# A change to a kernel

A Trainium2 kernel in raw Bass. Each change is traced through the code before it is run; then its result is given, and at the end why.

## The inputs

From the reference program:

~~~python
kernel_name = 'mk_prb_d1_jaxref_r8_68b791'
~~~

The reference program's inputs, by name, type and shape:

~~~text
L0_attn_x: float32 [8, 512, 256]
L0_attn_Wq: float32 [16, 256, 16]
L0_attn_bq: float32 [16, 16]
L0_attn_Wk: float32 [16, 256, 16]
L0_attn_bk: float32 [16, 16]
L0_attn_Wv: float32 [16, 256, 16]
L0_attn_bv: float32 [16, 16]
L0_attn_Wo: float32 [256, 256]
L0_attn_bo: float32 [256]
L0_ffn_gate_weight: float32 [64, 256]
L0_ffn_inv_mapping: int32 [8, 8]
L0_ffn_mask_up_W: float32 [8, 256, 8]
L0_ffn_gate_W: float32 [8, 176, 256]
L0_ffn_gate_qa: float32 [8, 8, 8, 256]
L0_ffn_gate_qb: float32 [8, 8, 176, 8]
L0_ffn_gate_scale: float32 [8, 176]
L0_ffn_up_W: float32 [8, 176, 256]
L0_ffn_up_qa: float32 [8, 8, 8, 256]
L0_ffn_up_qb: float32 [8, 8, 176, 8]
L0_ffn_up_scale: float32 [8, 176]
L0_ffn_down_W: float32 [8, 256, 176]
L0_ffn_down_qa: float32 [8, 8, 8, 176]
L0_ffn_down_qb: float32 [8, 8, 256, 8]
L0_ffn_down_scale: float32 [8, 256]
L0_ffn_sh_gate_W: float32 [352, 256]
L0_ffn_sh_up_W: float32 [352, 256]
L0_ffn_sh_down_W: float32 [256, 352]
~~~

## The kernel

This version passes the check below. Parts that the changes do not touch are left out, as marked.

~~~python
from contextlib import ExitStack
import numpy as np
import concourse.bass as bass
from concourse import mybir
F32 = mybir.dt.float32
F32R = mybir.dt.float32r
BF16 = mybir.dt.bfloat16
I32 = mybir.dt.int32
ALU = mybir.AluOpType
ACT = mybir.ActivationFunctionType
AX = mybir.AxisListType.X
ds = bass.ds
P = 128
C = 256
KC = C // P
B, TT = 8, 512
T = B * TT
BLK = TT // P
NBLK = T // P
H, D = 16, 16
HQ = 4
NQ = H // HQ
NQUAD = B * NQ
E, F, K, R, TOPK = 64, 8, 8, 8, 6
I = 176
# ... lines 26 to 28 left out
SCALE = float(D) ** -0.5
# ... lines 30 to 37 left out
SW = E + F
SG = KC * 6 * P
SD = 3 * C
# ... lines 41 to 48 stand in the diff
P_W = 1280
def wait_first(eng, passed, sem, value):
    eng.wait_ge(sem, value)
    eng.sem_inc(passed, 1)
# ... lines 53 to 56 left out
def project(nc, a, g):
    with ExitStack() as ctx:
        sb = lambda n, s, d: ctx.enter_context(nc.sbuf_tensor(n, s, d))
        psum = lambda n, s, d: ctx.enter_context(nc.psum_tensor(n, s, d))
        sem = lambda n: ctx.enter_context(nc.semaphore(n))
# ... lines 62 to 70 left out
        vt = [sb(f"v_tok{s}", [P, BLK, H, 32], F32) for s in range(2)]
        qf = [sb(f"qk_f{j}", [P, TT], F32) for j in range(4)]
        rest = [sb(f"qk_rest{j}", [P, TT], F32) for j in range(4)]
        qs = [sb(f"qk_split{s}", [P, 4, 3, TT], BF16) for s in range(2)]
# ... lines 75 to 80 left out
        qkv_kept = [sem(f"qkv_kept{s}") for s in range(2)]
        stats, aggregated, eps_added, root, rooted, normed = map(sem, "stats aggregated eps_added root rooted normed".split())
        turned, x_rounded, x_rest = map(sem, "x_turned x_rounded x_rest".split())
        groups, evacuated = sem("groups_done"), sem("groups_evacuated")
# ... lines 85 to 96 stand in the diff
                sp.sem_inc(logits_kept, 1)
                sp.sem_inc(v_turned, 2)
                sp.sem_inc(v_kept, 1)
                sp.sem_inc(rest1, 4)
                sp.sem_inc(part3, 4)
                sp.dma_start(xin[0][:], a["x"][0].rearrange("(b p) c -> p b c", p=P)).then_inc(x_in[0], 16)
                sp.dma_start(pw, a["pw"]).then_inc(pw_in, 16)
                for dst, src in g["consts"] + [(causal, a["causal"])]:
                    sp.dma_start(dst, src).then_inc(const_in, 16)
                sp.dma_start(xin[1][:], a["x"][1].rearrange("(b p) c -> p b c", p=P)).then_inc(x_in[1], 16)
                sp.dma_start(g["shared"][:], a["shared"][:, 0:SG + SD]).then_inc(g["shared_in"], 16)
                def tile(t, s, more):
                    if more:
                        sp.wait_ge(turned, t + 1)
                        sp.dma_start(xin[s][:], a["x"][ds(t + 2, 1)].rearrange("o (b p) c -> p (o b) c", p=P)).then_inc(x_in[s], 16)
                    sp.wait_ge(v_kept, 2 * t + 3)
# ... lines 113 to 126 stand in the diff
                    nc.vector.memset(vt[s][:, :, :, D:D + 1], 1.0)
                    nc.vector.memset(vt[s][:, :, :, D + 1:32], 0.0)
                def norm(t, i, s):
# ... lines 130 to 132 left out
                    for b in range(BLK):
                        wait_first(dve, passed, stats, BLK * t + b + 1)
# ... lines 135 to 144 left out
                def x_low(t, s):
                    dve.wait_ge(x_rounded, t + 1)
                    tok = ds(t * TT, TT)
                    nc.vector.tensor_tensor(g["x_lo"][:, :, tok], tp[:], g["x_hi"][:, :, tok].bitcast(F32), ALU.subtract).then_inc(x_rest, 1)
                def split(t, s, j):
                    dve.wait_ge(evacuated, EV_TILE * t + EV_TILE + EV[3 + j])
                    dve.wait_ge(part3, 4 * t + j + 1)
                    nc.vector.tensor_tensor(rest[j][:], qf[j][:], qs[s][:, j, 0], ALU.subtract).then_inc(rest1, 1)
                    dve.wait_ge(rest1, 4 * t + j + 5)
                    nc.vector.tensor_copy(qs[s][:, j, 1], rest[j][:]).then_inc(part2, 1)
                def tile(t, i, s, more):
                    if more:
# ... lines 157 to 163 stand in the diff
                                              vp[:].rearrange("p b (h d) -> p b h d", d=D)).then_inc(v_kept, 1)
                    split(t, s, 0)
                    split(t, s, 1)
# ... lines 167 to 183 left out
            def _(pool):
                with pool.Fori(0, B // 2) as i:
                    for s in range(2):
                        for j in range(4):
                            pool.wait_ge(part2, 8 * i + 4 * s + j + 1)
                            nc.gpsimd.tensor_tensor(qs[s][:, j, 2], rest[j][:], qs[s][:, j, 1], ALU.subtract).then_inc(part3, 1)
            @block.scalar
            def _(act):
                def x_high(t, i, s):
                    wait_first(act, passed, turned, t + 1)
                    nc.scalar.activation(g["x_hi"][:, :, ds(t * TT, TT)], tp[:], ACT.Copy).then_inc(x_rounded, 1)
# ... lines 195 to 197 left out
                def evacuate(t, i, s, n):
# ... lines 199 to 203 left out
                    elif n <= 2:
                        act.wait_ge(v_turned, 2 * t + n)
                        nc.scalar.activation(vf[n - 1][:], bank[:], ACT.Identity, bias=g["bias"][:, n:n + 1]).then_inc(evacuated, 1)
# ... lines 207 to 213 stand in the diff
                    if more:
                        take_root(t + 1, 1 - s)
                    for n in range(5):
# ... lines 217 to 231 left out
            def _(pe):
# ... lines 233 to 239 left out
                def group(t, s, n):
# ... lines 241 to 254 left out
                def tile(t, s, more):
# ... lines 256 to 259 left out
                    wait_first(pe, passed, logits_kept, t + 1)
# ... lines 261 to 279 left out
def reached(eng, sem, value):
    if not isinstance(value, int) or value > 0:
        eng.wait_ge(sem, value)
def route_and_share(nc, a, g):
    with ExitStack() as ctx:
        sb = lambda n, s, d: ctx.enter_context(nc.sbuf_tensor(n, s, d))
        psum = lambda n, s, d: ctx.enter_context(nc.psum_tensor(n, s, d))
        sem = lambda n: ctx.enter_context(nc.semaphore(n))
# ... lines 288 to 308 left out
        exped, exped2, dense_turned, dense_copied, picked, soft_turned, soft_copied, soft_rounded, soft_split = map(
            sem, "sm_exped se_exped dense_turned dense_copied picked soft_turned soft_copied soft_rounded soft_split".split())
        passed = sem("route_passed")
# ... lines 312 to 333 left out
        with nc.Block() as block:
            @block.sync
            def _(sp):
                def load_y(t, s):
                    sp.dma_start(g["y"][:, :, tokens(t)], a["x_t"].rearrange("(c p) t -> p c t", p=P)[:, :, tokens(t)]).then_inc(y_in[s], 16)
                def keep(t, s):
                    wait_first(sp, passed, soft_copied, t + 1)
                    sp.dma_start(g["sw_scr"][:, tokens(t)], sw_t[s][:]).then_inc(kept[s], 16)
                    wait_first(sp, passed, soft_split, t + 1)
                    for part, src in enumerate((sw_hi, sw_lo, sw_hi)):
                        sp.dma_start(g["cat_scr"][:, part * K:(part + 1) * K, tokens(t)], src[s][:].bitcast(F32)).then_inc(kept[s], 16)
                for s in range(2):
                    sp.sem_inc(kept[s], 64)
                sp.sem_inc(soft_rounded, 1)
                sp.sem_inc(soft_turned, 1)
# ... lines 349 to 351 left out
                def tile(t, s, first):
                    if not first:
                        keep(t - 1, 1 - s)
                        wait_first(sp, passed, added, t)
# ... lines 356 to 362 left out
            def _(dve):
# ... lines 364 to 371 left out
                def softmax_b(t):
                    base = N1 * t
                    wait_first(dve, passed, exped, t + 1)
# ... lines 375 to 379 left out
                    wait_first(dve, passed, first_half, base + 5)
# ... lines 381 to 383 left out
                    wait_first(dve, passed, first_half, base + 6)
                    nc.vector.memset(top[:, :, TOPK:8], -1.0).then_inc(first_half, 1)
                    wait_first(dve, passed, first_half, base + 7)
# ... lines 387 to 392 left out
                def experts_a(t):
# ... lines 394 to 397 left out
                    wait_first(dve, passed, second_half, base + 1)
# ... lines 399 to 402 left out
                    wait_first(dve, passed, second_half, base + 3)
# ... lines 404 to 406 left out
                def experts_b(t):
                    base = N2 * t
                    wait_first(dve, passed, exped2, t + 1)
# ... lines 410 to 420 left out
                def gate(t, s, j):
                    dve.wait_ge(gated, 3 * t + j + 1)
                    slot = slot_of(s, j)
                    nc.vector.tensor_tensor(sg[slot][:], sg[slot][:], gu[slot][1][:], ALU.mult).then_inc(product, 1)
                def loaded(t, s):
                    return 8 * (t + s)
                def add(t, s, count):
                    dve.wait_ge(summed, t + 1)
                    dve.wait_ge(y_in[s], count)
# ... lines 430 to 459 left out
            def _(act):
                def silu(t, s, j):
                    slot = slot_of(s, j)
                    act.wait_ge(gate_up, 3 * t + j + 1)
                    reached(act, h_ready, 3 * t + j - 1)
                    nc.scalar.activation(sg[slot][:], gu[slot][0][:], ACT.Silu).then_inc(gated, 1)
# ... lines 466 to 479 left out
                def tile(t, s, first):
                    silu(t, s, 0)
                    act.wait_ge(first_half, N1 * t + 2)
                    nc.scalar.activation(work[:], work[:], ACT.Exp).then_inc(exped, 1)
# ... lines 484 to 510 left out
            def _(pe):
                def gates(t, s, j, first):
                    slot = slot_of(s, j)
# ... lines 514 to 537 left out
                def turn_dense(t, first):
                    if not first:
                        pe.wait_ge(soft_rounded, t)
                    wait_first(pe, passed, first_half, N1 * t + N1)
                    turn(dense, E).then_inc(dense_turned, 1)
                def turn_soft(t, following):
                    pe.wait_ge(dense_copied, following)
                    wait_first(pe, passed, second_half, N2 * t + N2)
                    turn(soft, SW).then_inc(soft_turned, 1)
                def pick_entries(t):
                    wait_first(pe, passed, dense_copied, t + 1)
# ... lines 549 to 570 left out
    def expert(e, ws, first=False, last=False):
        for t in range(B):
            tile(e, t, ws, first and t == 0, last)
    expert(0, 0, first=True)
# ... lines 575 to 578 left out
def experts(nc, a, g):
    with ExitStack() as ctx:
        sb = lambda n, s, d: ctx.enter_context(nc.sbuf_tensor(n, s, d))
        psum = lambda n, s, d: ctx.enter_context(nc.psum_tensor(n, s, d))
        sem = lambda n: ctx.enter_context(nc.semaphore(n))
# ... lines 584 to 593 left out
        gu_ps = [psum(f"expert_gu{m}", [P, TT], F32) for m in range(3)]
# ... lines 595 to 600 left out
        PIECES = [slice(0, 4 * P), slice(4 * P, WX), slice(WX, WX + WS), slice(WX + WS, WX + WS + 3 * P), slice(WX + WS + 3 * P, WE)]
# ... lines 602 to 615 left out
        lo = lambda sl: slice(sl.start + WE, sl.stop + WE)
        IRP = 64
        HALVES = ((0, slice(0, P)), (1, slice(0, IR)))
        q_st = [sb(f"q_stack{s}", [P, HQ, TT], BF16) for s in range(2)]
        k_st = [sb(f"k_stack{s}", [P, HQ, TT], BF16) for s in range(2)]
        v_st = sb("v_stack", [P, BLK, HQ * 32], F32)
        mx = sb("row_max", [P, HQ * BLK], F32)
        mrest = sb("row_max_rest", [P, HQ * BLK], F32)
        mparts = sb("row_max_parts", [P, 3, HQ * BLK], BF16)
        m_t = sb("row_max_t", [3 * HQ * BLK, P], BF16)
        prob = sb("prob", [P, HQ, P_W], F32)
        y_out = sb("y_out", [P, TT], F32)
        ma_ps = psum("max_ps", [P, TT], F32)
        s_ps = psum("score_ps", [P, TT], F32)
        y_ps = psum("y_ps", [P, TT], F32)
        qk_in = [sem(f"qk_in{s}") for s in range(2)]
# ... lines 632 to 644 stand in the diff
                def load_wrep(n, e, t):
                    s, tok = t % 2, slice(t * TT, (t + 1) * TT)
                    reached(sp, weighted2, n - 1)
                    for half in range(2):
                        sp.dma_start(wrep[s][half * 64:half * 64 + 64], g["sw_scr"][ds(e * K, K), tok].unsqueeze(1).broadcast_to([K, R, TT])).then_inc(wrep_in[s], 16)
                def load_cat(n, e, t):
                    reached(sp, gu_done, 3 * n - 2)
                    sp.dma_start(cat[0:3 * K].bitcast(F32), g["cat_scr"][ds(e, 1), :, t * TT:(t + 1) * TT].rearrange("o k t -> (o k) t")).then_inc(cat_in, 16)
                def load_srep(n, e, t):
                    reached(sp, scaled, 2 * n)
                    sp.dma_start(srep[:], g["sw_scr"][ds(e + E, 1), t * TT:(t + 1) * TT].to_broadcast([P, TT])).then_inc(srep_in, 16)
                def load_piece(f, p):
                    slot = p % 2
                    reached(sp, piece_split, NP * f + (p - 1 if p >= 2 else 0))
                    if p == 2:
                        wait_first(sp, passed, cat_mm, f + 1)
                    src = a["experts"][ds(f, 1), :, PIECES[p]].rearrange("e p n -> (e p) n")
                    sp.dma_start(raw[slot][:, 0:src.shape[1]], src).then_inc(raw_in[slot], 16)
                def load_mask(f):
                    reached(sp, piece_scaled, 2 * f)
                    sp.dma_start(aux[:, 0:WM], a["experts"][ds(f, 1), :, WE:WE + WM].rearrange("e p n -> (e p) n")).then_inc(aux_in, 16)
                def load_scales(f, p):
# ... lines 667 to 671 left out
                    sp.dma_start(aux[:, 0:cols.stop - cols.start], a["scales"][ds(f, 1), cols].to_broadcast([P, cols.stop - cols.start])).then_inc(aux_in, 16)
                def load_weights(f, t):
# ... lines 674 to 680 left out
                        load_piece(f, 3)
                    elif t == 5:
                        load_scales(f, 4)
# ... lines 684 to 694 stand in the diff
                    sp.dma_start(g["y_scr"][ds(b, 1), q].rearrange("o p t -> (o p) t"), y_out[:]).then_inc(y_kept, 16)
                def step(e, t, ws, first, last):
                    n, q = 8 * e + t, t // 2
                    quad = 4 * e + q
                    more = not (last and t == B - 1)
                    following = (n + 1, e, t + 1) if t < B - 1 else (n + 1, e + 1, 0)
                    if t % 2 == 0:
                        sp.wait_ge(m_copied, quad + 1)
                        sp.dma_start(q_st[q % 2][KS:KM].rearrange("j h t -> j (h t)").rearrange("j (n t) -> j n t", t=P), m_t[:]).then_inc(m_in, 16)
                        if not first:
                            wait_first(sp, passed, y_copied, quad)
                            if t == 0:
                                keep_y(e - 1, NQ - 1)
                            else:
                                keep_y(e, q - 1)
                            load_v(e, q)
                    if more:
# ... lines 712 to 718 stand in the diff
                            load_qk(e + 1, q - 2)
                    if more:
# ... lines 721 to 735 left out
                keep_y(B - 1, NQ - 1)
                sp.wait_ge(y_kept, 16 * NQUAD)
            @block.vector
            def _(dve):
# ... lines 740 to 742 left out
                for s in range(2):
                    last_set = nc.vector.memset(k_st[s][KS:KM], 1.0)
                last_set.then_inc(zeroed, 1)
                def weight(n, e, t):
                    s = t % 2
# ... lines 748 to 756 stand in the diff
                    dve.wait_ge(out_done, 2 * n + c + 1)
                    v = g["y"][:, c, t * TT:(t + 1) * TT]
                    nc.vector.tensor_tensor(v, out_ps[:], v, ALU.add).then_inc(added, 1)
                def finish_cat(f, ws):
                    dve.wait_ge(cat_rounded, f + 1)
                    v = w[ws][:, 2 * WE:WALL]
# ... lines 763 to 768 left out
                def maximum(quad, x):
                    wd = (x % BLK + 1) * P
                    wait_first(dve, passed, row_scored, NBLOCK * quad + x + 1)
                    nc.vector.tensor_tensor_reduce(out=ma_ps[:, 0:wd], in0=ma_ps[:, 0:wd], in1=g["causal_bf"][:, TT - wd:TT],
                                                   scale=1.0, scalar=NEG, op0=ALU.add, op1=ALU.max,
                                                   accum_out=mx[:, x:x + 1]).then_inc(maxed, 1)
                def split_max(quad):
                    dve.wait_ge(maxed, NBLOCK * quad + NBLOCK)
                    reached(dve, m_turned, quad)
                    nc.vector.tensor_scalar(mparts[:, 0], mx[:], -1.0, None, ALU.mult).then_inc(m_part, 1)
                    dve.wait_ge(m_part, 4 * quad + 1)
                    nc.vector.scalar_tensor_tensor(mrest[:], mx[:], -1.0, mparts[:, 0], ALU.mult, ALU.subtract).then_inc(m_part, 1)
                    dve.wait_ge(m_part, 4 * quad + 2)
                    nc.vector.tensor_copy(mparts[:, 1], mrest[:]).then_inc(m_part, 1)
                    dve.wait_ge(m_part, 4 * quad + 3)
                    nc.vector.tensor_tensor(mparts[:, 2], mrest[:], mparts[:, 1], ALU.subtract).then_inc(m_part, 1)
                def copy_y(quad):
                    dve.wait_ge(mixed, quad + 1)
                    reached(dve, y_kept, 16 * quad)
                    nc.vector.tensor_copy(y_out[:], y_ps[:]).then_inc(y_copied, 1)
                def step(e, t, ws, first, last):
                    n, q = 8 * e + t, t // 2
# ... lines 791 to 832 stand in the diff
                        split_max(quad + 1)
                for x in range(NBLOCK):
                    maximum(0, x)
# ... lines 836 to 840 left out
                weight2(last_step, 1)
# ... lines 842 to 845 left out
            def _(act):
                def round_h(n, c, rows):
                    act.wait_ge(scaled, 2 * n + c + 1)
                    reached(act, out_done, 2 * n)
                    nc.scalar.activation(h_hi[c][rows], h[c][rows], ACT.Copy).then_inc(h_rounded, 1)
                def round_piece(f, ws, p):
# ... lines 852 to 856 left out
                    nc.scalar.activation(w[ws][:, cols], raw[p % 2][:, 0:cols.stop - cols.start], ACT.Copy).then_inc(piece_rounded, 1)
                def round_cat(f, ws):
                    act.wait_ge(cat_mm, f + 1)
                    nc.scalar.activation(w[ws][:, 2 * WE:WALL], y_ps[:], ACT.Copy).then_inc(cat_rounded, 1)
                def round_low2(n):
# ... lines 862 to 876 stand in the diff
                        else:
                            o = prob[:, 2 * pair:2 * pair + 2, 1024:P_W]
# ... lines 879 to 902 stand in the diff
                            round_cat(e + 1, 1 - ws)
                        for p in ROUND_AT[t]:
                            round_piece(e + 1, 1 - ws, p)
# ... lines 906 to 911 left out
                for half in HALVES:
                    round_h(last_step, *half)
                round_low2(last_step)
            @block.gpsimd
            def _(pool):
                def rest_h(n):
                    for c, rows in HALVES:
                        pool.wait_ge(h_rounded, 2 * n + c + 1)
                        nc.gpsimd.tensor_tensor(h_lo[c][rows], h[c][rows], h_hi[c][rows].bitcast(F32), ALU.subtract).then_inc(h_ready, 1)
# ... lines 921 to 924 left out
                def split_piece(f, ws, p):
                    cols = PIECES[p]
# ... lines 927 to 934 stand in the diff
                                                pattern=[[0, 2], [1, P]], channel_multiplier=-1).then_inc(masked, 1)
                def step(e, t, ws, first, last):
                    n = 8 * e + t
# ... lines 938 to 951 stand in the diff
                        for p in ROUND_AT[t]:
                            split_piece(e + 1, 1 - ws, p)
# ... lines 954 to 956 left out
                    split_piece(0, 0, p)
                walk(pool, step)
# ... lines 959 to 968 stand in the diff
                    reached(pe, weighted2, n - 1)
                    from_x(low_ps[:], 0, t, ws, True).then_inc(low_done, 1)
                def low_rank2(n, ws, weights_out):
                    pe.wait_ge(h_ready, 2 * n + 2)
                    pe.wait_ge(weighted, weights_out)
                    for c in range(2):
                        last = three_passes(nc, low_ps[:], w[ws][:, WDS(c, 0)], w[ws][:, lo(WDS(c, 0))], h_hi[c][:], h_lo[c][:], c == 0, c == 1)
                    last.then_inc(low2_done, 1)
                def out(n, ws, m):
                    reached(pe, added, 2 * n + m)
                    three_passes(nc, out_ps[:], w[ws][:, WDS(0, 1 + m)], w[ws][:, lo(WDS(0, 1 + m))], h_hi[0][:], h_lo[0][:], True, False)
                    pe.wait_ge(low2_ready, n + 1)
                    three_passes(nc, out_ps[:], w[ws][:, WDS(1, 1 + m)], w[ws][:, lo(WDS(1, 1 + m))], h_hi[1][:], h_lo[1][:],
                                 False, True).then_inc(out_done, 1)
                def row_scores(quad, slot, x):
                    hd, blk = x // BLK, x % BLK
                    reached(pe, maxed, NBLOCK * quad + x)
                    nc.tensor.matmul(ma_ps[:, 0:(blk + 1) * P], q_st[slot][0:KS, hd, blk * P:(blk + 1) * P],
                                     k_st[slot][0:KS, hd, 0:(blk + 1) * P], start=True, stop=True).then_inc(row_scored, 1)
# ... lines 988 to 995 stand in the diff
                        last = nc.tensor.matmul(s_ps[:, at:at + TT - i * P], k_st[slot][0:KM, hd, i * P:(i + 1) * P],
                                                q_st[slot][0:KM, hd, i * P:TT], start=True, stop=True)
                    last.then_inc(scored, 1)
# ... lines 999 to 1003 left out
                def mix(quad, stacked):
                    pe.wait_ge(masked, 8 * quad + 8)
                    pe.wait_ge(v_in, 16 * quad + 16)
                    reached(pe, y_copied, quad)
                    pe.wait_ge(cat_ready, stacked)
                    for i in range(BLK):
                        for hd in range(HQ):
                            last = nc.tensor.matmul(y_ps[32 * hd:32 * hd + 32, i * P:TT], v_st[:, i, 32 * hd:32 * hd + 32],
# ... lines 1012 to 1047 stand in the diff
                        stack(e + 1)
# ... lines 1049 to 1068 stand in the diff
                for x in range(NBLOCK):
                    row_scores(0, 0, x)
                walk(pe, step)
# ... lines 1072 to 1075 left out
def project_out(nc, a, g):
    with ExitStack() as ctx:
        sb = lambda n, s, d: ctx.enter_context(nc.sbuf_tensor(n, s, d))
        psum = lambda n, s, d: ctx.enter_context(nc.psum_tensor(n, s, d))
        sem = lambda n: ctx.enter_context(nc.semaphore(n))
# ... lines 1081 to 1083 left out
        den = sb("sums", [P, B, H * TT // P], F32)
# ... lines 1085 to 1095 left out
        with nc.Block() as block:
            @block.sync
            def _(sp):
                for t in range(B):
                    sp.dma_start(den[:, t], g["y_heads"][t, :, D].rearrange("h (k n) -> h k n", n=n_den)).then_inc(den_in, 16)
# ... lines 1101 to 1104 left out
                for t in range(B):
# ... lines 1106 to 1108 left out
                    for c in range(KC):
                        sp.dma_start(yp[s][:, c], g["y_heads"][t, c * 8:c * 8 + 8, 0:D]).then_inc(y_in[s], 16)
                        sp.dma_start(rden[s][:, c], g["r_scr"][t, c * 8:c * 8 + 8].unsqueeze(1).broadcast_to([8, D, TT])).then_inc(y_in[s], 16)
# ... lines 1112 to 1164 left out
                            last = three_passes(nc, out_ps[s][:, m], wo[0][:, WO(c, m)], wo[1][:, WO(c, m)],
                                                yn_hi[s][:, c], yn_lo[s][:, c], c == 0, c == KC - 1)
                    last.then_inc(projected, 1)
# ... lines 1168 to 1174 stand in the diff
    g["r_scr"] = scratch("r_scr", [B, H, TT], F32)
    g["sw_scr"] = scratch("sw_scr", [SW, T], F32)
    g["cat_scr"] = scratch("cat_scr", [F, 3 * K, T], F32)
    with ExitStack() as ctx:
        sb = lambda n, s, d: ctx.enter_context(nc.sbuf_tensor(n, s, d))
        for n, s, d in (("y", [P, KC, T], F32), ("x_hi", [P, KC, T], F32R), ("x_lo", [P, KC, T], F32R), ("bias", [P, GW + KC], F32),
# ... lines 1181 to 1192 left out
def lay_out(inputs):
    k = {n.replace("L0_attn_", "at_").replace("L0_ffn_", ""): np.asarray(v) for n, v in inputs.items()}
    z = lambda *s: np.zeros(s, np.float32)
    chunks = lambda m: m.reshape(-1, P, m.shape[1]).transpose(1, 0, 2)
    heads = lambda m: m.transpose(1, 0, 2).reshape(C, H * D)
    pad = lambda m, cols: np.concatenate([m, z(m.shape[0], cols - m.shape[1])], 1)
    o = {"x": k["at_x"], "x_t": k["at_x"].reshape(T, C).T}
    groups = [pad(k["gate_weight"].T, P)]
# ... lines 1201 to 1206 stand in the diff
    bias += [k["at_bo"][c * P:(c + 1) * P] for c in range(KC)]
    o["bias"] = np.stack(bias, 1)
    pairs = []
    for i in range(3):
        pairs += [pad(k[n][i * P:(i + 1) * P].T, P) for n in ("sh_gate_W", "sh_up_W")]
    down = np.concatenate([k["sh_down_W"].T, z(3 * P - 2 * I, C)], 0)
    gate_up = chunks(np.concatenate(pairs, 1)).reshape(P, KC, 6, P).transpose(0, 2, 1, 3)
    o["shared"] = np.concatenate([gate_up.reshape(P, SG), chunks(down).reshape(P, SD),
                                  chunks(k["at_Wo"]).reshape(P, SO)], 1)
    o["inv"] = k["inv_mapping"].reshape(1, E)
    third = lambda gate, up: np.concatenate([pad(gate, 64), pad(up, 64)], 1)
    ex, sc = [], []
    for f in range(F):
        gw, uw = k["gate_W"][f].T, k["up_W"][f].T
        low = np.concatenate([k["gate_qa"][f].reshape(K * R, C).T, k["up_qa"][f].reshape(K * R, C).T], 1)
        wx = chunks(np.concatenate([low, gw[:, :P], uw[:, :P], third(gw[:, P:], uw[:, P:])], 1)).reshape(P, WX)
        qb = [k[n][f].transpose(0, 2, 1).reshape(K * R, -1) for n in ("gate_qb", "up_qb", "down_qb")]
        ws = np.concatenate([
# ... lines 1225 to 1254 left out
~~~

## The check

Each version is built for the chip and then run in the instruction-level simulator with its race detector on. The run must end, and the outputs must be finite and agree with the reference within bounds. A version can fail by a data race, a semaphore race, a deadlock, NaN or inf, wrong values, a read of memory that it has not written, or a refusal by the build. The simulator fills memory that was never written with NaN and refuses most reads of bytes that still belong to an earlier tile.

## Change 1, to the kernel above

~~~diff
--- before.py
+++ after.py
@@ -41,8 +41,8 @@
 SO = KC * C
 SALL = SG + SD + SO
 PW = KC * GW * P
-Q_PART = [0, 0, 0, 1, 1, 2]
-K_PART = [0, 1, 2, 0, 1, 0]
+Q_RUNS = [(0, 0, 3), (3, 1, 2), (5, 2, 1)]
+K_RUNS = [(0, 0, 3), (3, 0, 2), (5, 0, 1)]
 KS = 6 * D
 KM = KS + 3
 P_OFF = [0, TT, 1024, 896]
@@ -85,12 +85,13 @@
         logits_turned, logits_kept, v_turned, v_kept = map(sem, "logits_turned logits_kept v_turned v_kept".split())
         rest1, part2, part3 = map(sem, "qk_rest1 qk_part2 qk_part3".split())
         passed = sem("passed")
+        QKV = 9 * 16
         EV, EV_TILE = [1, 2, 3, 5, 7, 9, 11], 11
         with nc.Block() as block:
             @block.sync
             def _(sp):
                 for s in range(2):
-                    sp.sem_inc(qkv_kept[s], 80)
+                    sp.sem_inc(qkv_kept[s], QKV)
                 sp.sem_inc(x_rest, 1)
                 sp.sem_inc(evacuated, EV_TILE)
                 sp.sem_inc(logits_turned, 1)
@@ -113,14 +114,17 @@
                     sp.dma_start(g["v_scr"][ds(t, 1)].rearrange("b p n -> (b p) n"), vt[s][:].rearrange("p b h d -> p (b h d)")).then_inc(qkv_kept[s], 16)
                     for j in range(4):
                         wait_first(sp, passed, part3, 4 * t + j + 5)
-                        sp.dma_start(g["qk_scr"][j, :, :, ds(t * TT, TT)].rearrange("s p t -> p s t"), qs[s][:, j]).then_inc(qkv_kept[s], 16)
+                        for half in range(2):
+                            rows = slice(half * HQ * D, (half + 1) * HQ * D)
+                            dst = g["qk_scr"][ds(t, 1), 2 * (j % 2) + half, j // 2].rearrange("o s p t -> (o p) s t")
+                            sp.dma_start(dst, qs[s][rows, j]).then_inc(qkv_kept[s], 16)
                 with sp.Fori(0, B // 2 - 1) as i:
                     for s in range(2):
                         tile(2 * i + s, s, True)
                 for s in range(2):
                     tile(B - 2 + s, s, False)
                 for s in range(2):
-                    sp.wait_ge(qkv_kept[s], 40 * B + 80)
+                    sp.wait_ge(qkv_kept[s], QKV * (B // 2 + 1))
             @block.vector
             def _(dve):
                 for s in range(2):
@@ -157,7 +161,7 @@
                         norm(t + 1, i + s, 1 - s)
                     dve.wait_ge(logits_turned, t + 2)
                     nc.vector.tensor_copy(g["logits"][:, ds(t * BLK, BLK), :], lp[:]).then_inc(logits_kept, 1)
-                    dve.wait_ge(qkv_kept[s], 80 * i + 80)
+                    dve.wait_ge(qkv_kept[s], QKV * i + QKV)
                     for c in range(2):
                         dve.wait_ge(v_turned, 2 * t + c + 3)
                         nc.vector.tensor_copy(vt[s][:, :, 8 * c:8 * c + 8, 0:D],
@@ -207,7 +211,7 @@
                     else:
                         j = n - 3
                         act.wait_ge(rest1, 4 * t + j + 1)
-                        act.wait_ge(qkv_kept[s], 80 * i + 80)
+                        act.wait_ge(qkv_kept[s], QKV * i + QKV)
                         nc.scalar.activation(qf[j][:], bank[:], ACT.Identity, bias=g["bias"][:, n:n + 1]).then_inc(evacuated, 1)
                         nc.scalar.activation(qs[s][:, j, 0], bank[:], ACT.Identity, bias=g["bias"][:, n:n + 1]).then_inc(evacuated, 1)
                 def tile(t, i, s, more):
@@ -632,13 +636,14 @@
         v_in, m_in, y_kept, passed = sem("v_in"), sem("m_in"), sem("y_kept"), sem("passed")
         row_scored, maxed, m_part, m_turned, m_copied = map(sem, "row_scored maxed m_part m_turned m_copied".split())
         scored, exped, masked, mixed, y_copied = map(sem, "scored exped masked mixed y_copied".split())
-        NLOAD = 12 * 16
+        NLOAD = (len(Q_RUNS) + len(K_RUNS)) * 16
         NBLOCK = HQ * BLK
-        NGROUP = 5
-        GROUP_AT = [[3, 4, 5, 6, 7], [0, 1, 2, 3, 4]]
+        NGROUP = 10
+        ROWS_AT = ["x0b", "x1a", "x1b", "x2a", "x2b", "L2", "LR", "O1"]
+        GROUP_AT = [{"L2": 0, "O0": 1, "LR": 2, "O1": 3}, {"x0a": 4, "x0b": 5, "x1b": 6, "x2b": 7, "L2": 8, "O0": 9}]
         last_step = 8 * F - 1
         ROUND_AT = [(), (0, 1), (), (), (2, 3), (), (4,), ()]
-        m_turned_out = ma_ps[0:3 * HQ * BLK, 0:P // 2].bitcast(BF16)
+        m_turned_out = s_ps[0:3 * HQ * BLK, 0:P // 2].bitcast(BF16)
         with nc.Block() as block:
             @block.sync
             def _(sp):
@@ -684,11 +689,14 @@
                         load_piece(f, 4)
                 def load_qk(b, q):
                     s = q % 2
-                    rows = slice((q % 2) * HQ * D, (q % 2 + 1) * HQ * D)
-                    for st, j, parts in ((q_st, q // 2, Q_PART), (k_st, 2 + q // 2, K_PART)):
-                        for slot, part in enumerate(parts):
-                            src = g["qk_scr"][j, part, rows, ds(b * TT, TT)].rearrange("(h d) t -> d h t", d=D)
-                            sp.dma_start(st[s][slot * D:(slot + 1) * D], src).then_inc(qk_in[s], 16)
+                    for st, j, runs in ((q_st, 0, Q_RUNS), (k_st, 1, K_RUNS)):
+                        for slots, part, count in runs:
+                            src = g["qk_scr"][ds(b, 1), q, j, part:part + (1 if j == 0 else count)]
+                            if j == 0:
+                                src = src.rearrange("o s (d h) t -> (o s) d (h t)", h=HQ).broadcast_to([count, D, HQ * TT])
+                            else:
+                                src = src.rearrange("o s (d h) t -> (o s d) (h t)", h=HQ)
+                            sp.dma_start(st[s][slots * D:(slots + count) * D].rearrange("p h t -> p (h t)"), src).then_inc(qk_in[s], 16)
                 def load_v(b, q):
                     sp.dma_start(v_st[:], g["v_scr"][ds(b, 1)].rearrange("o p (k n) -> p (o k) n", k=BLK)[:, :, q * HQ * 32:(q + 1) * HQ * 32]).then_inc(v_in, 16)
                 def keep_y(b, q):
@@ -712,7 +720,7 @@
                         load_cat(*following)
                         load_wrep(*following)
                     if t % 2 == 1 and not (last and q >= NQ - 2):
-                        wait_first(sp, passed, scored, NGROUP * n + NGROUP)
+                        wait_first(sp, passed, scored, NGROUP * quad + NGROUP)
                         if q < NQ - 2:
                             load_qk(e, q + 2)
                         else:
@@ -748,9 +756,11 @@
                     dve.wait_ge(low_done, n + 1)
                     dve.wait_ge(wrep_in[s], 32 * (4 * e + t // 2) + 32)
                     nc.vector.tensor_tensor(low[:], low_ps[:], wrep[s][:], ALU.mult).then_inc(weighted, 1)
-                def weight2(n, s):
+                def weight2(n, s, between=None):
                     dve.wait_ge(low2_done, n + 1)
                     nc.vector.tensor_tensor(low2[IRP:P], low_ps[IRP:P], wrep[s][IRP:P], ALU.mult).then_inc(weighted2, 1)
+                    if between:
+                        between("L2")
                     dve.wait_ge(low2_rounded, n + 1)
                     nc.vector.tensor_tensor(h_lo[1][IRP:P], low2[IRP:P], h_hi[1][IRP:P].bitcast(F32), ALU.subtract).then_inc(low2_ready, 1)
                 def add(n, t, c):
@@ -791,42 +801,43 @@
                     quad = 4 * e + q
                     before = (t - 1) % B
                     ahead = not (last and q == NQ - 1)
-                    def attend(i):
+                    def attend(at):
                         if ahead:
-                            maximum(quad + 1, 8 * (t % 2) + i)
+                            maximum(quad + 1, 8 * (t % 2) + ROWS_AT.index(at))
                     if first:
                         weight(0, 0, 0)
                     dve.wait_ge(low_rounded, n + 1)
                     nc.vector.tensor_tensor(low_lo[:], low[:], low_hi[:].bitcast(F32), ALU.subtract).then_inc(low_ready, 1)
+                    attend("x0b")
+                    attend("x1a")
                     if t % 2 == 0:
                         dve.wait_ge(m_turned, quad + 1)
                         reached(dve, m_in, 16 * quad)
                         nc.vector.tensor_copy(m_t[:], m_turned_out).then_inc(m_copied, 1)
-                    attend(0)
-                    attend(1)
-                    attend(2)
+                    attend("x1b")
+                    attend("x2a")
                     if t == 6 and not last:
                         scale_third(e + 1)
                     if t % 2 == 0 and not first:
                         copy_y(quad - 1)
-                    if not first:
-                        weight2(n - 1, 1 - t % 2)
-                    attend(3)
+                    attend("x2b")
+                    if first:
+                        attend("L2")
+                    else:
+                        weight2(n - 1, 1 - t % 2, attend)
                     dve.wait_ge(gated, 2 * n + 1)
                     dve.wait_ge(gu_done, 3 * n + 2)
                     nc.vector.tensor_tensor(h[0][:], h[0][:], gu_ps[1][:], ALU.mult).then_inc(product, 1)
                     dve.wait_ge(gated, 2 * n + 2)
                     nc.vector.tensor_tensor(h[1][0:IR], h[1][64:64 + IR], gu_ps[2][64:64 + IR], ALU.mult).then_inc(product, 1)
-                    attend(4)
                     if not first:
                         add(n - 1, before, 0)
-                    attend(5)
                     if not (last and t == B - 1):
                         weight(n + 1, e + (t + 1) // B, (t + 1) % B)
-                    attend(6)
+                    attend("LR")
                     if not first:
                         add(n - 1, before, 1)
-                    attend(7)
+                    attend("O1")
                     if t == 1 and not last:
                         finish_cat(e + 1, 1 - ws)
                     if t % 2 == 1 and ahead:
@@ -862,15 +873,16 @@
                     act.wait_ge(weighted2, n + 1)
                     nc.scalar.activation(h_hi[1][IRP:P], low2[IRP:P], ACT.Copy).then_inc(low2_rounded, 1)
                 def step(e, t, ws, first, last):
-                    n, q, pair = 8 * e + t, t // 2, t % 2
+                    n, q = 8 * e + t, t // 2
                     quad = 4 * e + q
-                    def attend(i):
-                        if i not in GROUP_AT[pair]:
+                    def attend(at):
+                        if at not in GROUP_AT[t % 2]:
                             return
-                        j = GROUP_AT[pair].index(i)
-                        if j == 0 and pair == 0:
+                        group = GROUP_AT[t % 2][at]
+                        pair, j = group // 5, group % 5
+                        if group == 0:
                             reached(act, mixed, quad)
-                        act.wait_ge(scored, NGROUP * n + j + 1)
+                        act.wait_ge(scored, NGROUP * quad + group + 1)
                         if j < 4:
                             o = prob[:, 2 * pair + j // 2, (j % 2) * TT:(j % 2 + 1) * TT]
                             nc.scalar.activation(o, s_ps[:], ACT.Exp, scale=SCALE).then_inc(exped, 1)
@@ -879,24 +891,26 @@
                             nc.scalar.activation(o, s_ps[:].rearrange("p (h t) -> p h t", h=2), ACT.Exp, scale=SCALE).then_inc(exped, 1)
                     act.wait_ge(weighted, n + 1)
                     nc.scalar.activation(low_hi[:], low[:], ACT.Copy).then_inc(low_rounded, 1)
+                    attend("x0a")
                     if not first:
                         round_h(n - 1, *HALVES[0])
-                    attend(0)
+                    attend("x0b")
                     if not first:
                         round_h(n - 1, *HALVES[1])
-                    attend(1)
-                    attend(2)
+                    attend("x1b")
+                    attend("x2b")
+                    attend("L2")
                     if not first:
                         round_low2(n - 1)
-                    attend(3)
                     act.wait_ge(gu_done, 3 * n + 1)
                     reached(act, h_ready, 2 * n)
                     nc.scalar.activation(h[0][:], gu_ps[0][:], ACT.Silu).then_inc(gated, 1)
                     act.wait_ge(gu_done, 3 * n + 3)
                     reached(act, low2_ready, n)
                     nc.scalar.activation(h[1][64:64 + IR], gu_ps[2][0:IR], ACT.Silu).then_inc(gated, 1)
-                    for i in range(4, 8):
-                        attend(i)
+                    attend("O0")
+                    attend("LR")
+                    attend("O1")
                     if not last:
                         if t == 1:
                             reached(act, out_done, 2 * 8 * e)
@@ -927,8 +941,8 @@
                     pool.wait_ge(piece_rounded, NP * f + p + 1)
                     nc.gpsimd.tensor_tensor(w[ws][:, lo(cols)], raw[p % 2][:, 0:cols.stop - cols.start],
                                             w[ws][:, cols].bitcast(F32), ALU.subtract).then_inc(piece_split, 1)
-                def mask(n, pair):
-                    wait_first(pool, passed, exped, NGROUP * n + NGROUP)
+                def mask(quad, pair):
+                    wait_first(pool, passed, exped, NGROUP * quad + 5 * pair + 5)
                     for i in range(BLK):
                         v = prob[:, 2 * pair:2 * pair + 2, P_OFF[i]:P_OFF[i] + P]
                         nc.gpsimd.affine_select(out=v, in_=v, compare_op=ALU.is_ge, fill=0.0, base=0,
@@ -938,14 +952,14 @@
                     if not first:
                         rest_h(n - 1)
                     if t % 2 == 1:
-                        mask(n - 1, 0)
+                        mask(4 * e + t // 2, 0)
                     for c, rows in HALVES:
                         pool.wait_ge(product, 2 * n + c + 1)
                         if c == 0:
                             pool.wait_ge(srep_in, 16 * n + 16)
                         nc.gpsimd.tensor_tensor(h[c][rows], h[c][rows], srep[rows], ALU.mult).then_inc(scaled, 1)
                     if t % 2 == 1:
-                        mask(n, 1)
+                        mask(4 * e + t // 2, 1)
                     if not last:
                         if t == 3:
                             scale_second(e + 1)
@@ -959,10 +973,12 @@
                 rest_h(last_step)
             @block.tensor
             def _(pe):
-                def from_x(out, m, t, ws, stop):
+                def from_x(out, m, t, ws, stop, between=None):
                     tok = slice(t * TT, (t + 1) * TT)
                     for c in range(KC):
                         three_passes(nc, out, w[ws][:, WXS(c, m)], w[ws][:, lo(WXS(c, m))], g["x_hi"][:, c, tok], g["x_lo"][:, c, tok], c == 0, False)
+                        if between and c == 0:
+                            between(f"x{m - 1}a")
                     return nc.tensor.matmul(out, w[ws][:, CATS(m)], cat[:], start=False, stop=stop)
                 def low_rank(n, t, ws):
                     pe.wait_ge(cat_in, 16 * n + 16)
@@ -988,8 +1004,9 @@
                 def turn_max(quad):
                     wait_first(pe, passed, m_part, 4 * quad + 4)
                     nc.tensor.transpose(m_turned_out, mparts[:].rearrange("p j n -> p (j n)"), g["ident_bf"][:]).then_inc(m_turned, 1)
-                def key_scores(n, slot, pair, j):
-                    reached(pe, exped, NGROUP * n + j)
+                def key_scores(quad, slot, group):
+                    pair, j = group // 5, group % 5
+                    reached(pe, exped, NGROUP * quad + group)
                     for hd, i, at in ([(j // 2, 0, 0)], [(j // 2, 1, 0), (j // 2, 3, 384)], [(j // 2, 0, 0)], [(j // 2, 1, 0), (j // 2, 3, 384)],
                                       [(0, 2, 0), (1, 2, 256)])[j]:
                         hd += 2 * pair
@@ -1012,36 +1029,36 @@
                                                     prob[:, hd, P_OFF[i]:P_OFF[i] + TT - i * P], start=(i == 0), stop=(i == BLK - 1))
                     last.then_inc(mixed, 1)
                 def step(e, t, ws, first, last):
-                    n, q, pair = 8 * e + t, t // 2, t % 2
+                    n, q = 8 * e + t, t // 2
                     quad = 4 * e + q
                     wp = 1 - ws if t == 0 else ws
                     ahead = not (last and q == NQ - 1)
-                    def attend(i):
-                        if i == 0 and pair == 0:
+                    def attend(at):
+                        if at in ROWS_AT and ahead:
+                            x = 8 * (t % 2) + ROWS_AT.index(at)
+                            if x == 0:
+                                pe.wait_ge(qk_in[(q + 1) % 2], NLOAD * (2 * e + (q + 1) // 2 + 1))
+                            row_scores(quad + 1, (q + 1) % 2, x)
+                        if at == "x1a" and t % 2 == 0:
                             turn_max(quad)
-                        if i == 1 and pair == 0 and not first:
+                        if at in GROUP_AT[t % 2]:
+                            group = GROUP_AT[t % 2][at]
+                            if group == 0:
+                                pe.wait_ge(m_in, 16 * quad + 16)
+                            key_scores(quad, q % 2, group)
+                        if at == "x1b" and t % 2 == 0 and not first:
                             mix(quad - 1, e + 1 if t == 0 or last else e + 2)
-                        if ahead:
-                            if i == 0 and pair == 0:
-                                pe.wait_ge(qk_in[(q + 1) % 2], NLOAD * (2 * e + (q + 1) // 2 + 1))
-                                pe.wait_ge(m_copied, quad + 1)
-                            row_scores(quad + 1, (q + 1) % 2, 8 * pair + i)
-                        if i in GROUP_AT[pair]:
-                            j = GROUP_AT[pair].index(i)
-                            if pair == 0 and j == 0:
-                                pe.wait_ge(m_in, 16 * quad + 16)
-                            key_scores(n, q % 2, pair, j)
                     if first:
                         pe.wait_ge(piece_split, NP)
                         pe.wait_ge(cat_ready, 1)
                         low_rank(0, 0, 0)
                     for m in range(3):
                         reached(pe, *((gated, 2 * n - 1), (product, 2 * n - 1), (product, 2 * n))[m])
-                        from_x(gu_ps[m][:], m + 1, t, ws, False)
-                        attend(m)
+                        from_x(gu_ps[m][:], m + 1, t, ws, False, attend)
+                        attend(f"x{m}b")
                     if not first:
                         low_rank2(n - 1, wp, n + 1)
-                    attend(3)
+                    attend("L2")
                     if t == 1 and not last:
                         pe.wait_ge(aux_in, 16 * (3 * e + 4))
                         reached(pe, y_copied, quad)
@@ -1049,20 +1066,19 @@
                     pe.wait_ge(low_ready, n + 1)
                     for m in range(3):
                         three_passes(nc, gu_ps[m][:], w[ws][:, WSS(m)], w[ws][:, lo(WSS(m))], low_hi[:], low_lo[:], False, True).then_inc(gu_done, 1)
-                    attend(4)
                     if not first:
                         out(n - 1, wp, 0)
-                    attend(5)
+                    attend("O0")
                     if t < B - 1:
                         low_rank(n + 1, t + 1, ws)
                     elif not last:
                         pe.wait_ge(piece_split, NP * (e + 2))
                         pe.wait_ge(cat_ready, e + 2)
                         low_rank(n + 1, 0, 1 - ws)
-                    attend(6)
+                    attend("LR")
                     if not first:
                         out(n - 1, wp, 1)
-                    attend(7)
+                    attend("O1")
                 pe.wait_ge(aux_in, 16)
                 stack(0)
                 pe.wait_ge(qk_in[0], NLOAD)
@@ -1168,7 +1184,7 @@
 def build(nc, a, out):
     g = {"out": out}
     scratch = lambda n, s, d: nc.dram_tensor(n, s, d, kind="Internal").ap()
-    g["qk_scr"] = scratch("qk_scr", [4, 3, P, T], BF16)
+    g["qk_scr"] = scratch("qk_scr", [B, NQ, 2, 3, D * HQ, TT], BF16)
     g["v_scr"] = scratch("v_scr", [B, P, BLK * H * 32], F32)
     g["y_scr"] = scratch("y_scr", [B, NQ, P, TT], F32)
     g["y_heads"] = g["y_scr"].rearrange("b q (h d) t -> b (q h) d t", d=32)
@@ -1201,6 +1217,9 @@
     bias = [z(P)]
     for n in ("v", "q", "k"):
         m, b = heads(k["at_W" + n]), k["at_b" + n].reshape(H * D)
+        if n != "v":
+            order = np.arange(H * D).reshape(NQ, HQ, D).transpose(0, 2, 1).reshape(-1)
+            m, b = m[:, order], b[order]
         groups += [m[:, c * P:(c + 1) * P] for c in range(2)]
         bias += [b[c * P:(c + 1) * P] for c in range(2)]
     o["pw"] = chunks(np.concatenate(groups, 1)).reshape(P, PW)
~~~

### Trace

1. Hunks in order.
- Constants: Q_PART/K_PART become Q_RUNS/K_RUNS.
- `project`, SP/DVE/ACT: `qkv_kept` goes from 80 to QKV = 144 per tile; each j stores two 64-row halves into the reshaped `qk_scr`.
- `experts` constants: NLOAD, NGROUP = 10, ROWS_AT, GROUP_AT; `m_turned_out` moves from `ma_ps` to `s_ps`.
- SP: `load_qk` uses 6 DMAs; the `scored` wait becomes per quad.
- DVE: row maxima sit at named places; `weight2` gets `between`; `m_t` is copied after "x1a".
- ACT: exp groups 0..9 are spread over two steps.
- Pool: `mask(quad, pair)`.
- PE: `from_x` gets `between`; `key_scores(quad, slot, group)`; `attend` is reordered; the `m_copied` wait goes.
- `build`/`lay_out`: `qk_scr` is [B, NQ, 2, 3, 64, TT]; q and k weight columns and biases are permuted.

2. Do the stores count right? One v store plus 4·2 halves is 9 DMAs, 144. Tile pair i waits for `QKV * i + QKV`: 144 at i = 0 from the initial `sem_inc`, 288 at i = 1, 576 at i = 3. The final wait is 144·5 = 720 = initial 144 + 4·144. Exact.

3. Does the data land where it is read? For j = 1, half = 1 the target is quad 3, side 0 (q); j = 2, half 0 gives quad 0, side 1 (k). `order` permutes (NQ, HQ, D) to (NQ, D, HQ), so row 4d+h of a half is head h, dim d, and "(d h) t" reads it so. Q runs give parts 0,0,0,1,1,2; K runs give 0,1,2,0,1,0, equal to the old lists. The K source merges s and d: the step of s is 64·TT = 16·(4·TT), regular. The Q source [count, 16, 2048] against a 2-D destination has the same form as the `load_wrep` broadcast of [K, R, TT] onto 64 rows. The destination starts at 0, 48 or 80 and steps whole rows in dim 0 only. Six DMAs give NLOAD 96 and the waits multiply it. The layout agrees.

4. Is a slot of q_st/k_st overwritten early? SP waits `scored` 10·quad+10, which group 9 at "O0" of the odd step raises, and only then loads quad+2 into that slot. `row_scores(quad, ...)` preceded on PE. Closed by that wait.

5. Do exp groups match on PE and ACT? Even step: L2, O0, LR, O1 → 0..3. Odd: x0a 4, x0b 5, x1b 6, x2b 7, L2 8, O0 9. Both engines visit these in that order. `key_scores` waits for `exped` 10·quad+group, so s_ps is free from the preceding group. Group 0 on ACT waits for `mixed` quad, and `mix(quad-1)` is at x1b, before L2. Pool masks pair 0 after 10·quad+5 (groups 0–4) and pair 1 after +10. These agree.

6. Is there a cycle? At an odd step, ACT runs low_hi, group 4, `round_h` 0, group 5, `round_h` 1; PE x0a/x0b need only exps already passed. Pool `rest_h` needs both `round_h`, then masks. At an even step, L2 group 0 on PE needs `m_in`, hence `m_copied`, hence `m_turned`: PE issues `turn_max` at x1a, and DVE copies after its x1a maximum, whose score PE issues before `turn_max`. DVE `copy_y` waits for x1b's mix and PE's x2b score waits for the x2a maximum only. `weight2` runs its L2 maximum before waiting for `low2_rounded`; PE scores L2 straight after `low_rank2`. No cycle shows.

7. Now the new home of the transposed maxima. `turn_max(quad)` writes `s_ps[0:48, 0:64]` after only `wait_first(pe, passed, m_part, 4 * quad + 4)`. The last earlier user of s_ps is the ACT exp of group 9 of quad-1, at "O0" of the preceding odd step, which brings `exped` to 10·quad. The question is what orders that read before the transpose. `key_scores` for group 9 waited only for `exped` 10·(quad-1)+9, the exp before it.

8. Middle trip, quad 1, n = 2. At x1a PE first runs `row_scores(2, 0, 1)`, waiting for `maxed` 16·2+1 = 33. That is the DVE maximum at x0b of step 2, which follows `dve.wait_ge(low_rounded, n + 1)` = 3. ACT raises that in step 2, after group 9 of step 1 in its queue, which the Trainium skill's PSUM page describes as strict FIFO. So the chain exists for ordinary quads. For quad 0, s_ps has no earlier reader.

9. Last quad: e = 7, q = 3, n = 62, quad = 31. `ahead = not (last and q == NQ - 1)` is False. Then `if at in ROWS_AT and ahead` skips the row score and its `maxed` wait. PE in step 62 before the transpose waits for: m = 0, `gated` 123, the first Silu of step 61; m = 1, `product` 123; `turn_max`, `m_part` 128. ACT in step 61 runs Silu, Silu, then `attend("O0")`, group 9 of quad 30. Both Silus precede the exp, so `gated` and `product` do not cover it.

10. Could `m_part` 128 cover it? `split_max(31)` ends DVE's step 61. In that step DVE waits for `low_rounded` 62, `low2_rounded` 61, and `gated` 123 and 124, all from ACT before O0; its later waits, `out_done`, `low_done`, `wrep_in`, `row_scored` and, in `split_max`, `m_turned`, come from PE or SP, and `maxed` and `m_part` from DVE itself. PE's waits in step 61 after O0: `low_rank(62)` wants `cat_in` and `weighted2` 61; `out(60, 1)` wants `added` 121 and `low2_ready` 61; row scores want `maxed`. The cat load waits for `gu_done`. None reaches `exped` 310.

11. Who waits for 310? Pool's `mask(30, 1)`, at the end of its step 61 after `scaled`, and PE's group 0 of `key_scores`, at L2 of step 62, after x1a. PE learns of it by `masked` 248 in `mix(30)`, at x1b, or by `h_ready` 124 in `low_rank2(61)`; both come after x1a. SP's `scored` wait is skipped for q ≥ 2 of the last expert, and counts PE writes anyway. So the ACT read of the s_ps bank and the PE transpose into it, partitions 0–47, are unordered. The skill's PSUM page says two engines in one bank and quadrant at once collide, and the hardware does not arbitrate.

12. Other side of the transpose: DVE reads s_ps for m_t, and group 0 waits for `m_in` 16·quad+16, which follows `m_copied`. Safe. Removing PE's `m_copied` wait before row scores is harmless, since ma_ps no longer holds the transpose.

13. Weighing: layout, counts and group ordering hold. The one fault is the missing order between exp group 9 of quad 30 and `turn_max(31)`. The intervening PE work makes the values likely correct in time, but a detector that follows semaphore order should report it. The left-out lines of `step` surroundings are not in this path. The forecast is a data race on s_ps in the last expert.

Verdict before the run: it fails with a data race (chance of passing: 14 in 100).

### Result

The version failed with a data race.

~~~text
PsumBankConflict: PSUM bank conflict (core 0): PE WRITE(score_ps) and the earlier Activation READ(score_ps) both use PSUM bank 6, partitions 0-31, and nothing orders them: the earlier instruction is Activation instruction #924 and engine PE is only synchronized with Activation instructions through #923.
Prior Instruction I-7246 : ACT Activation wait:S[scored]>=310 out=[dt.float32@prob_set+3584:[[5120, 128], [1280, 2], [1, 256]]] in=[dt.float32@score_ps_set:[[512, 128], [1, 512]], 0, 0.25, 0] func=ActivationFunctionType.Exp  update:S[exped]++1
Current Instruction I-12302 :  PE Matmult out=[dt.bfloat16@score_ps_set:[[1024, 48], [1, 128]]] in=[dt.bfloat16@ident_bf_set:[[128, 128], [1, 128]], dt.bfloat16@row_max_parts_set:[[48, 128], [1, 48]]] start_tensor_calc=True stop_tensor_calc=True is_transpose=True tile_size=(128, 64) tile_position=(0, 0)  update:S[m_turned]++1
~~~

## Trying a fix

Steps 9 to 11 found this fault. Activation #924, waiting `scored` 310, is group 9 of quad 30; I-12302 is the `turn_max(31)` transpose into bank 6. PE's ordering ends at #923. The moved `m_turned_out` needs `exped` 310 awaited inside `turn_max`, whatever `ahead` says.

~~~diff
--- before.py
+++ after.py
@@ -1003,4 +1003,5 @@
                                      k_st[slot][0:KS, hd, 0:(blk + 1) * P], start=True, stop=True).then_inc(row_scored, 1)
                 def turn_max(quad):
+                    reached(pe, exped, NGROUP * quad)
                     wait_first(pe, passed, m_part, 4 * quad + 4)
                     nc.tensor.transpose(m_turned_out, mparts[:].rearrange("p j n -> p (j n)"), g["ident_bf"][:]).then_inc(m_turned, 1)
~~~

For quad 31 the added wait asks for `exped` 310, the increment of the very exp that reads `score_ps`, so the transpose follows it. That exp needs only earlier PE scores and Silus, so no cycle arises. Quad 0 needs no wait. Group 0 of `key_scores` already waits for the same count, so later increments bring no new semaphore race. The remaining risk is a fault in the tail or the values that this one hid. Chance of passing: 87 in 100.

The patched version passed the check.

The run confirms that the wait closes the reported race in the simulator; the patched version was not run on a chip. It cures the fault: in the last quad PE now holds the transpose, and the work queued behind it, until that exp is done; in the other quads from 1 on the chain of step 8 already gave this order. The call at "x1a" could hold the wait too.

The forecast's "needs only earlier PE scores and Silus" is false: in ACT's queue the exp also follows `round_h` and `round_low2`, which wait for `scaled` and `weighted2`.

## Why change 1 failed

The rule is on the skill's PSUM page: accesses by two engines to one bank and quadrant must be kept apart. The chip does not arbitrate, so an overlap would raise `PSUM_COLLISION` and could spoil the exp's input. Whether they overlap in time is not run.

Before the change the transpose lay in `ma_ps`, whose reader is DVE; `m_part`, raised after DVE's maxima, covered those reads.

The trace in hindsight. The forecast was right, and by the real cause. Steps 9 to 11 decided it, and their counts recount correctly.

Step 6 has a false phrase: "PE x0a/x0b need only exps already passed". At x0b `key_scores` waits for `exped` 10·quad + 5, the group 4 exp of the same step. That exp waits for the x0a score and follows the `low_hi` copy in ACT's queue; neither needs the x0b score, so no cycle follows.

Step 13's "likely correct in time" is a guess that no run shows. The patched version's pass settles, for the simulator, the doubts about layout, DMA counts and deadlock.

To carry over. When a PSUM result moves to another bank, list the last read and the last write of that bank, in the quadrants concerned, by every other engine and find the wait, direct or through a chain of waits, that covers each, also in the last trip, where a guard such as `ahead` removes work whose waits gave the order by accident.
